# Pooling of the next image split between TensorE pixel sums with a ScalarE read and ScalarE sums, with a matching shift of squares between GpSimd and ScalarE

A Trainium2 kernel in raw Bass, reviewed for correctness before it was run.

## The reference

~~~python
import numpy as np
import jax
import jax.numpy as jnp
def _softmax(x, axis=-1):
    return jax.nn.softmax(x, axis=axis)
def _gelu(x):
    return jax.nn.gelu(x, approximate=True)
def _silu(x):
    return jax.nn.silu(x)
def _sigmoid(x):
    return jax.nn.sigmoid(x)
def _layernorm(x, axis=-1, eps=1e-05):
    m = jnp.mean(x, axis=axis, keepdims=True)
    v = jnp.var(x, axis=axis, keepdims=True)
    return (x - m) / jnp.sqrt(v + eps)
def _scatter_add(tgt, idx, src, axis=0):
    return tgt.at[idx].add(src)
def _segment_sum(src, seg, n):
    return jax.ops.segment_sum(src, seg, n)
kernel_name = 'mk_conv_seq_d2_conv_nchw192_r2_a106ce'
def setup_inputs(seed: int=0):
    np.random.seed(seed)
    _w = jnp.asarray
    def _rec_inputs():
        import jax
        import jax.numpy as jnp
        _gk = jax.random.key(seed)
        x = -4.65e-05 + 0.9999 * jax.random.normal(jax.random.fold_in(_gk, 1), (4, 96, 128, 128), jnp.float32)
        return x
    x = _rec_inputs()
    def _L0_conv_setup():
        import jax, jax.numpy as jnp
        import numpy as np
        DIM = 96
        K = 3
        RED = 4
        B, H, W = (4, 128, 128)
        EPS = 1e-05
        def _make_mask():
            m = np.ones((DIM, 1, K, K), np.float32)
            m[:, :, K // 2, K // 2:] = 0.0
            m[:, :, K // 2 + 1:] = 0.0
            return jnp.asarray(m)
        MASK = _make_mask()
        key = jax.random.key(seed)
        ks = jax.random.split(key, 4)
        r = DIM // RED
        return {'x': jax.random.normal(ks[0], (B, DIM, H, W), jnp.float32), 'w1': jax.random.normal(ks[1], (r, DIM), jnp.float32) * 0.05, 'gamma': jnp.ones((r,), jnp.float32), 'beta': jnp.zeros((r,), jnp.float32), 'running_mean': jnp.zeros((r,), jnp.float32), 'running_var': jnp.ones((r,), jnp.float32), 'w2': jax.random.normal(ks[2], (DIM * K * K, r), jnp.float32) * 0.05, 'b2': jnp.zeros((DIM * K * K,), jnp.float32), 'bias': jnp.zeros((DIM,), jnp.float32)}
    _L0_conv_all = _L0_conv_setup()
    _L0_conv_in = {k: v for k, v in _L0_conv_all.items() if k in ('w1', 'gamma', 'beta', 'running_mean', 'running_var', 'w2', 'b2', 'bias')}
    del _L0_conv_all
    def _L1_conv_setup():
        import jax, jax.numpy as jnp
        import numpy as np
        REPARAM_OFFSET = 2.0 ** (-18)
        PEDESTAL = REPARAM_OFFSET ** 2
        BETA_MIN = 1e-06
        BOUND_BETA = (BETA_MIN + PEDESTAL) ** 0.5
        BOUND_GAMMA = PEDESTAL ** 0.5
        INVERSE = False
        def _nn_init(v):
            return jnp.sqrt(jnp.maximum(v + PEDESTAL, PEDESTAL))
        def _nn_reparam(v, bound):
            return jnp.square(jnp.maximum(v, bound)) - PEDESTAL
        key = jax.random.key(seed)
        N, C, H, W = (4, 96, 128, 128)
        x = jax.random.normal(key, (N, C, H, W), dtype=jnp.float32)
        beta = _nn_init(jnp.ones((C,), dtype=jnp.float32))
        gamma = _nn_init(0.1 * jnp.eye(C, dtype=jnp.float32))
        return {'x': x, 'beta': beta, 'gamma': gamma}
    _L1_conv_all = _L1_conv_setup()
    _L1_conv_in = {k: v for k, v in _L1_conv_all.items() if k in ('beta', 'gamma')}
    del _L1_conv_all
    return {'x': x, 'L0_conv_w1': _L0_conv_in['w1'], 'L0_conv_gamma': _L0_conv_in['gamma'], 'L0_conv_beta': _L0_conv_in['beta'], 'L0_conv_running_mean': _L0_conv_in['running_mean'], 'L0_conv_running_var': _L0_conv_in['running_var'], 'L0_conv_w2': _L0_conv_in['w2'], 'L0_conv_b2': _L0_conv_in['b2'], 'L0_conv_bias': _L0_conv_in['bias'], 'L1_conv_beta': _L1_conv_in['beta'], 'L1_conv_gamma': _L1_conv_in['gamma']}
def reference(x, L0_conv_w1, L0_conv_gamma, L0_conv_beta, L0_conv_running_mean, L0_conv_running_var, L0_conv_w2, L0_conv_b2, L0_conv_bias, L1_conv_beta, L1_conv_gamma):
    import jax
    import jax.numpy as jnp
    def _L0_conv_ref(x, w1, gamma, beta, running_mean, running_var, w2, b2, bias):
        import jax, jax.numpy as jnp
        import numpy as np
        DIM = 96
        K = 3
        RED = 4
        B, H, W = (4, 128, 128)
        EPS = 1e-05
        def _make_mask():
            m = np.ones((DIM, 1, K, K), np.float32)
            m[:, :, K // 2, K // 2:] = 0.0
            m[:, :, K // 2 + 1:] = 0.0
            return jnp.asarray(m)
        MASK = _make_mask()
        b, c, h, w = x.shape
        pooled = x.mean(axis=(2, 3))
        t = pooled @ w1.T
        t = gamma * (t - running_mean) * jax.lax.rsqrt(running_var + EPS) + beta
        t = jax.nn.relu(t)
        wt = t @ w2.T + b2
        wt = wt.reshape(b * DIM, 1, K, K) * jnp.tile(MASK, (b, 1, 1, 1))
        out = jax.lax.conv_general_dilated(x.reshape(1, b * c, h, w), wt, window_strides=(1, 1), padding=((1, 1), (1, 1)), feature_group_count=b * DIM, dimension_numbers=('NCHW', 'OIHW', 'NCHW'))
        out = out + jnp.tile(bias, (b,))[None, :, None, None]
        return out.reshape(b, c, h, w)
    def _L1_conv_ref(x, beta, gamma):
        import jax, jax.numpy as jnp
        import numpy as np
        REPARAM_OFFSET = 2.0 ** (-18)
        PEDESTAL = REPARAM_OFFSET ** 2
        BETA_MIN = 1e-06
        BOUND_BETA = (BETA_MIN + PEDESTAL) ** 0.5
        BOUND_GAMMA = PEDESTAL ** 0.5
        INVERSE = False
        def _nn_init(v):
            return jnp.sqrt(jnp.maximum(v + PEDESTAL, PEDESTAL))
        def _nn_reparam(v, bound):
            return jnp.square(jnp.maximum(v, bound)) - PEDESTAL
        beta_eff = _nn_reparam(beta, BOUND_BETA)
        gamma_eff = _nn_reparam(gamma, BOUND_GAMMA)
        x2 = x * x
        denom_sq = jnp.einsum('nchw,ic->nihw', x2, gamma_eff)
        denom_sq = denom_sq + beta_eff[None, :, None, None]
        norm = jnp.sqrt(denom_sq) if INVERSE else jax.lax.rsqrt(denom_sq)
        return x * norm
    def _gn(v, G=32, eps=1e-05):
        B_, C_, H_, W_ = v.shape
        g = v.reshape(B_, G, C_ // G, H_, W_)
        m = jnp.mean(g, axis=(2, 3, 4), keepdims=True)
        s = jnp.var(g, axis=(2, 3, 4), keepdims=True)
        return ((g - m) / jnp.sqrt(s + eps)).reshape(v.shape)
    def _ln_c(v, eps=1e-06):
        m = jnp.mean(v, axis=1, keepdims=True)
        s = jnp.var(v, axis=1, keepdims=True)
        return (v - m) / jnp.sqrt(s + eps)
    def _ln_t(v, eps=1e-05):
        m = jnp.mean(v, axis=-1, keepdims=True)
        s = jnp.var(v, axis=-1, keepdims=True)
        return (v - m) / jnp.sqrt(s + eps)
    def _to_tokens(v):
        B_, C_, H_, W_ = v.shape
        return v.reshape(B_, C_, H_ * W_).transpose(0, 2, 1)
    def _from_tokens(t, like):
        B_, C_, H_, W_ = like.shape
        return t.transpose(0, 2, 1).reshape(B_, C_, H_, W_)
    x = _L0_conv_ref(x, L0_conv_w1, L0_conv_gamma, L0_conv_beta, L0_conv_running_mean, L0_conv_running_var, L0_conv_w2, L0_conv_b2, L0_conv_bias)
    x = _L1_conv_ref(x, L1_conv_beta, L1_conv_gamma)
    return x
_drawn_inputs = setup_inputs
def setup_inputs(seed=0):
    import zlib
    import numpy as np
    out = dict(_drawn_inputs(seed))
    spreads = {'L0_conv_gamma': (1.0, 0.6),
     'L0_conv_beta': (0.0, 0.1),
     'L0_conv_running_mean': (0.0, 0.1),
     'L0_conv_running_var': (1.0, 0.6),
     'L0_conv_b2': (0.0, 0.1),
     'L0_conv_bias': (0.0, 0.1),
     'L1_conv_beta': (1.0, 0.2)}
    factors = {'L0_conv_w1': 8.0, 'L1_conv_gamma': 5.155}
    for name, (base, spread) in spreads.items():
        noise = np.random.default_rng([zlib.crc32(name.encode()), seed]).standard_normal(out[name].shape)
        drawn = base * np.exp(spread * noise) if base else spread * noise
        out[name] = jnp.asarray(drawn.astype(out[name].dtype))
    for name, factor in factors.items():
        out[name] = (out[name] * factor).astype(out[name].dtype)
    return out
~~~

## The kernel before

This version passed the check below.

~~~python
from contextlib import ExitStack
import numpy as np
import concourse.bass as bass
from concourse import mybir
F32 = mybir.dt.float32
BF16 = mybir.dt.bfloat16
ALU = mybir.AluOpType
ACT = mybir.ActivationFunctionType
AX = mybir.AxisListType
BN_EPS = 1e-5
OFFSET = 2.0 ** -18
PEDESTAL = OFFSET ** 2
BETA_BOUND = (1e-6 + PEDESTAL) ** 0.5
GAMMA_BOUND = PEDESTAL ** 0.5
SLOTS = 3
QUARTERS = 4
UP_LEFT, UP, UP_RIGHT, LEFT = range(4)
TAPS = 4
TAP_ROW = {UP_LEFT: 0, UP: 0, UP_RIGHT: 0, LEFT: 1}
TAP_COL = {UP_LEFT: 0, UP: 1, UP_RIGHT: 2, LEFT: 0}
ACT_TAPS = ((UP,), (UP,), ())
PE_TAPS = ((), (), (UP, LEFT))
TAPS_UNIT = 3
FETCHES = (((0, 0), (0, 1), (0, 2)), ((1, 0), (1, 1), (1, 2)), ((2, 0), (2, 1), (2, 2), (3, 0)), ((3, 1), (3, 2)))
FETCH_FROM = 2
def conv_gdn(nc, x, par, biasrow, out, shape, widths):
    B, C, H, W = shape
    QR = H // QUARTERS
    CD = C // SLOTS
    P = C + CD
    ROWS = QR + 1
    UR = 8
    UNITS = QR // UR
    N = UR * W
    WP = W + 1
    BANK = 512
    G = P // TAPS
    BIAS_PARTS = 3
    CUT = QR // 2
    PIECES = [(h, s) for h in range(2) for s in range(SLOTS)]
    UNITS_ALL = B * UNITS
    BLOCKS = UNITS_ALL * SLOTS
    YS, WORKS = 9, 10
    DIAGONALS = [(s, tap) for s in range(SLOTS) for tap in PE_TAPS[s]]
    LOADS = 2 * 16
    LAST_PIECE = len(PIECES) - 1
    POOL_ON_ACT = ((0, "all", 0), (2, "all", 2), (4, "all", 4), (LAST_PIECE, "end", 6))
    POOL_ON_DVE = ((1, "all", 1), (3, "all", 3), (LAST_PIECE, "top", 5), (LAST_PIECE, "mid", 7))
    ACT_POOLS = len(POOL_ON_ACT)
    WAKING = 6
    LAST = BLOCKS - SLOTS
    ON_DVE = LAST - 1
    FOURTH = BLOCKS
    HALF = N // 2
    LAST_PARTS = ((LAST, 0, N), (LAST + 1, 0, N), (LAST + 2, 0, HALF), (LAST + 2, HALF, N), (FOURTH, 0, HALF), (FOURTH, HALF, N))
    assert P == 128 and N % BANK == 0
    ctx = ExitStack()
    with ctx:
        def sb(name, shape, dt=F32):
            return ctx.enter_context(nc.sbuf_tensor(name, shape, dt))
        def sem(name):
            return ctx.enter_context(nc.semaphore(name))
        ximg = sb("ximg", [P, 2, SLOTS, ROWS * WP])
        y = sb("y", [P, YS, N])
        work = sb("work", [P, WORKS, N])
        sqd = sb("sqd", [C, 2, N])
        pool_out = sb("pool_out", [P, (QR - CUT + 1) * WP], BF16)
        part = sb("part", [P, len(PIECES) + 2])
        taps = sb("taps", [P, 2 * SLOTS * TAPS])
        diag = sb("diag", [P, 2, len(DIAGONALS), P])
        ident = sb("ident", [P, P])
        hid = sb("hid", [P, TAPS])
        begun = sb("begun", [P, 1])
        bnw = sb("bnw", [P, 6])
        own_tap = sb("own_tap", [P, TAPS])
        beta_e = sb("beta_e", [P, SLOTS])
        gam_e = sb("gam_e", [C, C])
        par_s = sb("par_s", [P, par.shape[1]])
        w1r = sb("w1r", [P, SLOTS, TAPS, G])
        bias_f = sb("bias_f", [BIAS_PARTS * 32, 2, SLOTS * P])
        bias_b = sb("bias_b", [BIAS_PARTS * 32, SLOTS * P], BF16)
        bias_p = sb("bias_p", [BIAS_PARTS * 32, SLOTS, P], BF16)
        ones = sb("ones", [BIAS_PARTS * 32, BANK], BF16)
        warm = sb("warm", [P, 1])
        at = 0
        cols = {}
        for name, n in widths:
            cols[name] = par_s[:, at:at + n]
            at += n
        w1_s = cols["w1"].rearrange("p (s r) -> p s r", s=SLOTS)
        w2_s = cols["w2"].rearrange("p (s m) -> p s m", s=SLOTS)
        bias_s, bnp, beta_s, gam_s = cols["bias"], cols["bn"], cols["beta"], cols["gamma"][0:C]
        R = w1_s.shape[2]
        fourth = sqd[:, 1]
        psum = ctx.enter_context(nc.psum_tensor("psum", [P, SLOTS + 1, N], F32))
        par_loaded = sem("par_loaded")
        bias_loaded = sem("bias_loaded")
        x_loaded = [sem(f"x_loaded{i}") for i in range(len(PIECES))]
        warm_set = sem("warm_set")
        warmed = sem("warmed")
        bias_zeroed = sem("bias_zeroed")
        ident_zeroed = sem("ident_zeroed")
        ident_ready = sem("ident_ready")
        own_tap_written = sem("own_tap_written")
        var_ready = sem("var_ready")
        bn_root = sem("bn_root")
        const_step = sem("const_step")
        consts_ready = sem("consts_ready")
        bias_split = sem("bias_split")
        x_top = sem("x_top")
        sums_begun = sem("sums_begun")
        first_tap_ready = sem("first_tap_ready")
        first_tap_summed = sem("first_tap_summed")
        half_based = sem("half_based")
        pooled_act = sem("pooled_act")
        pooled_dve = sem("pooled_dve")
        hid_summed = sem("hid_summed")
        hid_begun = sem("hid_begun")
        hid_normed = sem("hid_normed")
        hid_ready = sem("hid_ready")
        taps_summed = sem("taps_summed")
        taps_ready = sem("taps_ready")
        diag_ready = sem("diag_ready")
        based_act = sem("based_act")
        based_pe = sem("based_pe")
        tap_added = sem("tap_added")
        convolved = sem("convolved")
        squared = sem("squared")
        squared_pool = sem("squared_pool")
        squared_fourth = sem("squared_fourth")
        d_moved = [sem(f"d_moved{i}") for i in range(2)]
        fourth_moved = [sem(f"fourth_moved{i}") for i in range(2)]
        summed = sem("summed")
        normed = sem("normed")
        scaled = sem("scaled")
        scaled_dve = sem("scaled_dve")
        stored = [sem(f"stored{i}") for i in range(WORKS)]
        def place(n):
            t, s = divmod(n, SLOTS)
            b, u = divmod(t, UNITS)
            return b, u, s
        def act_taps(n):
            return (UP,) if n >= LAST else ACT_TAPS[n % SLOTS]
        def pe_taps(n):
            return () if n >= LAST else PE_TAPS[n % SLOTS]
        def dve_taps(n):
            return [tap for tap in (UP_LEFT, LEFT, UP_RIGHT) if tap not in pe_taps(n)]
        def based(n):
            return sum(bool(act_taps(k)) for k in range(n + 1))
        def based_on_pe(n):
            return sum(bool(pe_taps(k)) for k in range(n + 1))
        def dve_adds(n):
            return sum(len(dve_taps(k)) - 1 for k in range(n + 1))
        def sums_pools(t):
            return t % UNITS < TAPS_UNIT and t // UNITS < B - 1
        def on_pool(n):
            t, s = divmod(n, SLOTS)
            return n < LAST and (s == 0 or s == 1 and sums_pools(t))
        def squares(n):
            return sum(on_pool(k) == on_pool(n) for k in range(n + 1))
        def sums(n):
            return psum[:, n % SLOTS]
        def den(n):
            k = {LAST - 2: 0, LAST: 0, LAST + 1: 1, LAST + 2: SLOTS, FOURTH: 2}.get(n, 1 if n % SLOTS == 1 else SLOTS)
            return psum[:, k]
        def wait_den_place(pe, n):
            if n == LAST - 2:
                pe.wait_ge(convolved, LAST + 1)
            elif n == LAST + 1:
                pe.wait_ge(convolved, LAST + 2)
            elif n == FOURTH:
                pe.wait_ge(convolved, BLOCKS + 1)
            elif n % SLOTS == 1 and n < LAST:
                pe.wait_ge(convolved, n + SLOTS + 1)
            elif n == LAST or n % SLOTS == 2:
                pe.wait_ge(normed, n - 1)
            elif n > 0:
                pe.wait_ge(normed, n)
        def d_count(t):
            return (t // 2 + 1) * 16 * SLOTS
        def img(b):
            return ximg[:, b % 2]
        def in_rows(ap):
            return ap.rearrange("p (r c) -> p r c", c=W)
        def tap_in(n, tap):
            b, u, s = place(n)
            rows = img(b)[:, s].rearrange("p (r c) -> p r c", c=WP)
            top, left = u * UR + TAP_ROW[tap], TAP_COL[tap]
            if left + W <= WP:
                return rows[:, top:top + UR, left:left + W]
            at = top * WP + left
            return img(b)[:, s, at:at + UR * WP].rearrange("p (r c) -> p r c", c=WP)[:, :, 0:W]
        def tap_w(b, s, tap):
            at = ((b % 2) * SLOTS + s) * TAPS + tap
            return taps[:, at:at + 1]
        def result(n):
            return y[:, n % YS]
        def held(n):
            return work[:, n % WORKS]
        def last_result(n):
            return fourth if n == FOURTH else result(n)[0:C]
        def hid_in(t):
            return sums(at(t, 2))[:, BANK:BANK + 1]
        def taps_in(t):
            return psum[:, SLOTS, BANK:BANK + SLOTS * TAPS]
        def first_hid_in():
            return psum[:, SLOTS, 0:1]
        def last_hid_in():
            return psum[:, 2, 0:1]
        def first_taps_in():
            return psum[:, 2, BANK:BANK + TAPS]
        def piece_rows(h):
            return (0, CUT) if h == 0 else (CUT, ROWS)
        def at(t, s):
            return t * SLOTS + s
        def loaded(i, b):
            return LOADS * (b + 1) - (LOADS // 2 if i == LAST_PIECE else 0)
        def load_rows(sp, b, s, top, end):
            i = PIECES.index((int(top >= CUT), s))
            landed = x_top if (b, i, top) == (0, LAST_PIECE, CUT) else x_loaded[i]
            rows = x[b, s, P * WP * top:P * WP * end].rearrange("(p f) -> p f", p=P)
            sp.dma_start(img(b)[:, s, top * WP:end * WP], rows).then_inc(landed, 16)
        def load_piece(sp, b, i):
            h, s = PIECES[i]
            r0, r1 = piece_rows(h)
            load_rows(sp, b, s, r0, r0 + UR)
            load_rows(sp, b, s, r0 + UR, r1)
        def load_second(sp, i):
            if i >= SLOTS:
                sp.wait_ge(convolved, i - SLOTS + 1)
            sp.wait_ge(x_loaded[i], loaded(i, 0))
            load_piece(sp, 1, i)
        def load_next(sp, b, u, s):
            last_user = (b * UNITS + u) * SLOTS + s
            sp.wait_ge(convolved, last_user + 1)
            i = PIECES.index((u // 2, s))
            sp.wait_ge(x_loaded[i], loaded(i, b + 1))
            load_rows(sp, b + 2, s, u * UR, (u + 1) * UR if u < UNITS - 1 else ROWS)
        def fetches(t):
            b, k = divmod(t - FETCH_FROM, UNITS)
            return [(b, u, s) for u, s in FETCHES[k]] if 0 <= b < B - 2 else []
        def store(sp, n):
            if not 0 <= n < LAST:
                return
            if n == ON_DVE:
                sp.wait_ge(scaled_dve, 1)
            else:
                sp.wait_ge(scaled, n + 1)
            sp.dma_start(out[n], held(n)).then_inc(stored[n % WORKS], 16)
        def move_fourth(sp, n, lo=0, hi=N):
            s = n - LAST
            sp.wait_ge(convolved, n + 2 if lo > 0 else n + 1)
            sp.wait_ge(summed, LAST - SLOTS)
            sp.dma_start(fourth[s * CD:(s + 1) * CD, lo:hi], result(n)[C:P, lo:hi]).then_inc(fourth_moved[int(lo > 0)], 16)
        def store_last(sp, k):
            n, lo, hi = LAST_PARTS[k]
            sp.wait_ge(scaled_dve, k + 2)
            sp.dma_start(out[n, 0:C, lo:hi], held(n)[0:C, lo:hi]).then_inc(stored[n % WORKS], 16)
        def stores(n):
            return 1 if n < LAST else sum(n == m for m, _, _ in LAST_PARTS)
        def wait_stored(engine, n):
            if n >= WORKS:
                engine.wait_ge(stored[n % WORKS], 16 * (n // WORKS))
        def wait_squared(engine, n):
            engine.wait_ge(squared_pool if on_pool(n) else squared, squares(n))
        def first_rows(i, part_of):
            r0, r1 = piece_rows(PIECES[i][0])
            mid, end = r0 + UR, r1 - UR // 2
            return {"all": (max(r0, 1), r1), "top": (r0, mid), "mid": (mid, end), "end": (end, r1)}[part_of]
        def pool_on_act(act, b, i, part_of, col, k):
            r0, r1 = first_rows(i, part_of)
            act.wait_ge(x_loaded[i], loaded(i, b))
            if k > 0:
                act.wait_ge(pooled_act, k)
            src = img(b)[:, PIECES[i][1], r0 * WP:r1 * WP]
            nc.scalar.activation(pool_out[:, 0:(r1 - r0) * WP], src, ACT.Copy,
                                 accum_out=part[:, col:col + 1]).then_inc(pooled_act, 1)
        def pool_next(act, t, k):
            b, u = divmod(t, UNITS)
            if b < B - 1 and u < TAPS_UNIT:
                i = 2 * u + k
                pool_on_act(act, b + 1, i, "all", i, ACT_POOLS + b * len(PIECES) + 2 * u + (1 - k))
        def pools_done(b):
            return ACT_POOLS + b * len(PIECES)
        def hidden(act, b, t):
            act.wait_ge(hid_summed, b + 1)
            nc.scalar.activation(bnw[:, 5:6], hid_in(t), ACT.Identity, bias=bnw[:, 1:2], scale=bnw[:, 0:1]).then_inc(hid_normed, 1)
            act.wait_ge(hid_normed, b + 1)
            nc.scalar.activation(hid[:, :], own_tap[:, :], ACT.Relu, scale=bnw[:, 5:6]).then_inc(hid_ready, 1)
        def read_taps(act, b, t):
            act.wait_ge(taps_summed, b + 1)
            half = SLOTS * TAPS
            nc.scalar.copy(taps[:, (b % 2) * half:(b % 2 + 1) * half], taps_in(t)).then_inc(taps_ready, 1)
            act.wait_ge(taps_ready, b + 1)
        def read_other_taps(act):
            act.wait_ge(taps_summed, 1)
            nc.scalar.copy(taps[:, TAPS:SLOTS * TAPS], taps_in(0)[:, TAPS:SLOTS * TAPS]).then_inc(taps_ready, 1)
            act.wait_ge(taps_ready, 1)
        def first_base_on_act(act):
            act.wait_ge(first_tap_ready, 1)
            nc.scalar.activation(in_rows(sums(0)[:, 0:HALF]), tap_in(0, UP)[:, 0:UR // 2], ACT.Identity,
                                 bias=bias_s[:, 0:1], scale=tap_w(0, 0, UP)).then_inc(based_act, 1)
        def diagonals(act, b):
            for k, (s, tap) in enumerate(DIAGONALS):
                nc.scalar.activation(diag[:, b % 2, k], ident[:, :], ACT.Copy, scale=tap_w(b, s, tap)).then_inc(diag_ready, 1)
        def wait_sums_place(engine, n):
            if n % SLOTS == 1 and n >= 2 * SLOTS:
                engine.wait_ge(normed, n - 2 * SLOTS + 1)
            elif n >= SLOTS:
                engine.wait_ge(convolved, n - SLOTS + 1)
        def base_on_act(act, n):
            if n >= BLOCKS or not act_taps(n):
                return
            b, u, s = place(n)
            wait_sums_place(act, n)
            nc.scalar.activation(in_rows(sums(n)), tap_in(n, UP), ACT.Identity,
                                 bias=bias_s[:, s:s + 1], scale=tap_w(b, s, UP)).then_inc(based_act, 1)
        def square(act, n):
            if not 0 <= n < LAST or on_pool(n):
                return
            act.wait_ge(convolved, n + 1)
            wait_stored(act, n)
            nc.scalar.activation(held(n), result(n), ACT.Square).then_inc(squared, 1)
        def move_d(act, n):
            if not 0 <= n < LAST:
                return
            t, s = divmod(n, SLOTS)
            wait_squared(act, n)
            if t >= 2:
                act.wait_ge(summed, (t - 2) * SLOTS + SLOTS)
            act.dma_start(sqd[s * CD:(s + 1) * CD, t % 2], held(n)[C:P]).then_inc(d_moved[t % 2], 16)
        def square_last(act, k):
            n, lo, hi = LAST_PARTS[k]
            act.wait_ge(convolved, n + 2 if lo > 0 else n + 1)
            wait_stored(act, n)
            nc.scalar.activation(held(n)[0:C, lo:hi], result(n)[0:C, lo:hi], ACT.Square).then_inc(squared, 1)
        def rsqrt(act, n):
            if not 0 <= n < LAST:
                return
            act.wait_ge(summed, n + 1)
            s = n % SLOTS
            nc.scalar.activation(held(n), den(n), ACT.Abs_reciprocal_sqrt, bias=beta_e[:, s:s + 1]).then_inc(normed, 1)
        def rsqrt_last(act, k):
            n, lo, hi = LAST_PARTS[k]
            act.wait_ge(summed, LAST + k + 1)
            nc.scalar.activation(held(n)[0:C, lo:hi], den(n)[0:C, lo:hi], ACT.Abs_reciprocal_sqrt,
                                 bias=beta_e[0:C, 0:1]).then_inc(normed, 1)
        def hidden_sum(to, s, col, first, last):
            return nc.tensor.matmul(to, w1r[:, s].rearrange("p t g -> p (t g)"), col, start=first, stop=last)
        def keep_awake(k):
            for _ in range(WAKING):
                nc.tensor.matmul(psum[:, k, 0:BANK], bias_p[:, 0], ones[:, :], start=True, stop=True)
        def first_hidden_sums(pe):
            rest = ((0, pooled_act, 1), (2, pooled_act, 2), (1, pooled_dve, 1), (3, pooled_dve, 2), (4, pooled_act, 3),
                    (LAST_PIECE, pooled_dve, 3))
            for k, (i, pooled, count) in enumerate(rest):
                pe.wait_ge(pooled, count)
                ins = hidden_sum(first_hid_in(), PIECES[i][1], part[:, i:i + 1], k == 0, k == len(rest) - 1)
                if k == 2:
                    keep_awake(2)
            ins.then_inc(sums_begun, 1)
            s = PIECES[LAST_PIECE][1]
            pe.wait_ge(pooled_act, ACT_POOLS)
            hidden_sum(last_hid_in(), s, part[:, 6:7], True, False)
            pe.wait_ge(pooled_dve, len(POOL_ON_DVE))
            hidden_sum(last_hid_in(), s, part[:, 7:8], False, True).then_inc(hid_summed, 1)
        def first_tap_sums(pe):
            pe.wait_ge(hid_ready, 1)
            nc.tensor.matmul(first_taps_in(), w2_s[:, 0], hid[:, :], start=True, stop=True).then_inc(first_tap_summed, 1)
            for s in range(1, SLOTS):
                ins = nc.tensor.matmul(taps_in(0)[:, s * TAPS:(s + 1) * TAPS], w2_s[:, s], hid[:, :], start=True, stop=True)
            ins.then_inc(taps_summed, 1)
        def hidden_sums(pe, b, t):
            pe.wait_ge(pooled_act, pools_done(b))
            wait_sums_place(pe, at(t, 2))
            for i, (_, s) in enumerate(PIECES):
                ins = hidden_sum(hid_in(t), s, part[:, i:i + 1], i == 0, i == LAST_PIECE)
            ins.then_inc(hid_summed, 1)
        def tap_sums(pe, b, t):
            pe.wait_ge(hid_ready, b + 1)
            pe.wait_ge(normed, at(t - 2, 2) + 1)
            for s in range(SLOTS):
                ins = nc.tensor.matmul(taps_in(t)[:, s * TAPS:(s + 1) * TAPS], w2_s[:, s], hid[:, :], start=True, stop=True)
            ins.then_inc(taps_summed, 1)
        def base_on_pe(pe, n, halves):
            if n >= BLOCKS or not pe_taps(n):
                return
            b, u, s = place(n)
            added = list(pe_taps(n))
            pe.wait_ge(diag_ready, (b + 1) * len(DIAGONALS))
            wait_sums_place(pe, n)
            if n < SLOTS:
                pe.wait_ge(first_tap_ready, 1)
            rows = BANK // W
            for j in halves:
                if j > 0 and u == TAPS_UNIT and b < B - 1:
                    pe.wait_ge(hid_normed, b + 2)
                dst = sums(n)[:, j * BANK:(j + 1) * BANK]
                nc.tensor.matmul(dst, bias_p[:, s], ones[:, :], start=True, stop=False)
                for tap in added:
                    ins = nc.tensor.matmul(in_rows(dst), diag[:, b % 2, DIAGONALS.index((s, tap))],
                                           tap_in(n, tap)[:, j * rows:(j + 1) * rows], start=False, stop=tap == added[-1])
            if j == N // BANK - 1:
                ins.then_inc(based_pe, 1)
        def denominators(pe, n):
            if not 0 <= n < LAST:
                return
            t, s = divmod(n, SLOTS)
            wait_squared(pe, n)
            pe.wait_ge(d_moved[t % 2], d_count(t))
            wait_den_place(pe, n)
            if n == 0:
                pe.wait_ge(taps_ready, 1)
            for j in range(0, N, BANK):
                for g in range(SLOTS):
                    own = slice(g * CD, (g + 1) * CD)
                    nc.tensor.matmul(den(n)[own, j:j + BANK], gam_e[:, own], held(n)[0:C, j:j + BANK], start=True, stop=True)
                ins = nc.tensor.matmul(den(n)[C:P, j:j + BANK], gam_e[:, s * CD:(s + 1) * CD],
                                       sqd[:, t % 2, j:j + BANK], start=True, stop=True)
            ins.then_inc(summed, 1)
        def denominators_last(pe, k):
            n, lo, hi = LAST_PARTS[k]
            if n == FOURTH:
                pe.wait_ge(squared_fourth, 2 if lo > 0 else 1)
            else:
                pe.wait_ge(squared, squares(LAST - 1) + k + 1)
            if lo == 0:
                wait_den_place(pe, n)
            for j in range(lo, hi, BANK):
                ins = nc.tensor.matmul(den(n)[0:C, j:j + BANK], gam_e[:, :], held(n)[0:C, j:j + BANK], start=True, stop=True)
            ins.then_inc(summed, 1)
        def pool_on_dve(dve, i, part_of, col):
            r0, r1 = first_rows(i, part_of)
            if part_of == "top":
                dve.wait_ge(x_top, 16)
            else:
                dve.wait_ge(x_loaded[i], loaded(i, 0))
            nc.vector.reduce_sum(part[:, col:col + 1], img(0)[:, PIECES[i][1], r0 * WP:r1 * WP], AX.X).then_inc(pooled_dve, 1)
        def begin_first_hidden(dve):
            dve.wait_ge(consts_ready, 1)
            dve.wait_ge(sums_begun, 1)
            nc.vector.tensor_scalar(begun[:, :], first_hid_in(), bnw[:, 0:1], bnw[:, 1:2], ALU.mult, ALU.add).then_inc(hid_begun, 1)
        def first_hidden(dve):
            dve.wait_ge(hid_summed, 1)
            dve.wait_ge(hid_begun, 1)
            nc.vector.scalar_tensor_tensor(out=bnw[:, 5:6], in0=last_hid_in(), scalar=bnw[:, 0:1], in1=begun[:, :],
                                           op0=ALU.mult, op1=ALU.add).then_inc(hid_normed, 1)
            dve.wait_ge(own_tap_written, TAPS + 1)
            dve.wait_ge(hid_normed, 1)
            nc.vector.tensor_scalar(hid[:, :], own_tap[:, :], bnw[:, 5:6], 0.0, ALU.mult, ALU.max).then_inc(hid_ready, 1)
        def first_base(dve):
            dve.wait_ge(first_tap_summed, 1)
            nc.vector.tensor_copy(taps[:, 0:TAPS], first_taps_in()).then_inc(first_tap_ready, 1)
            dve.wait_ge(first_tap_ready, 1)
            low = slice(HALF, N)
            nc.vector.tensor_scalar(in_rows(sums(0)[:, low]), tap_in(0, UP)[:, UR // 2:], tap_w(0, 0, UP), bias_s[:, 0:1],
                                    ALU.mult, ALU.add).then_inc(half_based, 1)
        def add_tap(n, tap, src, dst):
            b, u, s = place(n)
            return nc.vector.scalar_tensor_tensor(out=in_rows(dst), in0=tap_in(n, tap), scalar=tap_w(b, s, tap),
                                                  in1=in_rows(src), op0=ALU.mult, op1=ALU.add)
        def conv(dve, n):
            b, u, s = place(n)
            *first, last = dve_taps(n)
            if pe_taps(n):
                dve.wait_ge(based_pe, based_on_pe(n))
            else:
                dve.wait_ge(based_act, based(n))
            if n == 0:
                dve.wait_ge(half_based, 1)
            if n == 1 or b > 0 and (u, s) == (0, 0):
                dve.wait_ge(taps_ready, b + 1)
            for k, tap in enumerate(first):
                add_tap(n, tap, sums(n), sums(n)).then_inc(tap_added, 1)
                dve.wait_ge(tap_added, dve_adds(n) - len(first) + k + 1)
            if n >= YS:
                dve.wait_ge(scaled, n - YS + 1)
            if n < BLOCKS - 1:
                add_tap(n, last, sums(n), result(n)).then_inc(convolved, 1)
                return
            for lo in (0, HALF):
                part_of, r = slice(lo, lo + HALF), lo // W
                nc.vector.scalar_tensor_tensor(out=in_rows(result(n)[:, part_of]), in0=tap_in(n, last)[:, r:r + UR // 2],
                                               scalar=tap_w(b, s, last), in1=in_rows(sums(n)[:, part_of]),
                                               op0=ALU.mult, op1=ALU.add).then_inc(convolved, 1)
        def scale_on_dve(dve, n):
            dve.wait_ge(normed, n + 1)
            nc.vector.tensor_tensor(held(n), result(n), held(n), ALU.mult).then_inc(scaled_dve, 1)
        def scale_last(dve, k):
            n, lo, hi = LAST_PARTS[k]
            dve.wait_ge(normed, LAST + k + 1)
            part_of = held(n)[0:C, lo:hi]
            nc.vector.tensor_tensor(part_of, last_result(n)[:, lo:hi], part_of, ALU.mult).then_inc(scaled_dve, 1)
        def square_fourth(dve, k):
            n, lo, hi = LAST_PARTS[k]
            dve.wait_ge(fourth_moved[0], 16 * SLOTS)
            if lo > 0:
                dve.wait_ge(fourth_moved[1], 16)
            wait_stored(dve, n)
            nc.vector.tensor_tensor(held(n)[0:C, lo:hi], fourth[:, lo:hi], fourth[:, lo:hi], ALU.mult).then_inc(squared_fourth, 1)
        def square_on_pool(pool, n):
            if not 0 <= n < LAST or not on_pool(n):
                return
            pool.wait_ge(convolved, n + 1)
            wait_stored(pool, n)
            nc.gpsimd.tensor_tensor(held(n), result(n), result(n), ALU.mult).then_inc(squared_pool, 1)
        def scale(pool, n):
            if not 0 <= n < ON_DVE:
                return
            pool.wait_ge(normed, n + 1)
            nc.gpsimd.tensor_tensor(held(n), result(n), held(n), ALU.mult).then_inc(scaled, 1)
        block = ctx.enter_context(nc.Block())
        @block.sync
        def _(sp):
            for i in range(len(PIECES)):
                load_piece(sp, 0, i)
            for i in range(len(PIECES)):
                load_second(sp, i)
            for t in range(UNITS_ALL - 1):
                for b, u, s in fetches(t):
                    load_next(sp, b, u, s)
                store(sp, at(t - 2, 1))
                store(sp, at(t - 2, 2))
                store(sp, at(t - 1, 0))
            store(sp, LAST - 5)
            move_fourth(sp, LAST)
            store(sp, LAST - 4)
            move_fourth(sp, LAST + 1)
            store(sp, LAST - 3)
            move_fourth(sp, LAST + 2, 0, HALF)
            move_fourth(sp, LAST + 2, HALF, N)
            store(sp, LAST - 2)
            store(sp, LAST - 1)
            for k in range(len(LAST_PARTS)):
                store_last(sp, k)
            for k in range(WORKS):
                sp.wait_ge(stored[k], 16 * sum(stores(n) for n in range(k, FOURTH + 1, WORKS)))
        @block.scalar
        def _(act):
            act.dma_start(par_s[:, :], par[:, :]).then_inc(par_loaded, 16)
            act.wait_ge(bias_zeroed, 1)
            for i in range(BIAS_PARTS):
                act.dma_start(bias_f[32 * i:32 * i + 1, 0], biasrow[:, :]).then_inc(bias_loaded, 16)
            act.wait_ge(warm_set, 1)
            nc.scalar.activation(warm[:, :], warm[:, :], ACT.Abs_reciprocal_sqrt).then_inc(warmed, 1)
            act.wait_ge(var_ready, 1)
            nc.scalar.activation(bnw[:, 3:4], bnw[:, 2:3], ACT.Abs_reciprocal_sqrt).then_inc(bn_root, 1)
            for k, (i, part_of, col) in enumerate(POOL_ON_ACT):
                pool_on_act(act, 0, i, part_of, col, k)
            act.wait_ge(own_tap_written, TAPS + 1)
            act.wait_ge(consts_ready, 1)
            act.wait_ge(ident_ready, 1)
            first_base_on_act(act)
            read_other_taps(act)
            diagonals(act, 0)
            for t in range(UNITS_ALL - 1):
                b, u = divmod(t, UNITS)
                chain = u == TAPS_UNIT and b < B - 1
                rsqrt(act, at(t - 2, 1))
                square(act, at(t - 1, 2))
                move_d(act, at(t - 1, 1))
                move_d(act, at(t - 1, 2))
                base_on_act(act, at(t, 1))
                rsqrt(act, at(t - 2, 2))
                if chain:
                    hidden(act, b + 1, t)
                    read_taps(act, b + 1, t)
                    diagonals(act, b + 1)
                base_on_act(act, at(t + 1, 0))
                pool_next(act, t, 1)
                rsqrt(act, at(t - 1, 0))
                move_d(act, at(t, 0))
                pool_next(act, t, 0)
                square(act, at(t, 1))
            rsqrt(act, LAST - 5)
            square(act, LAST - 1)
            move_d(act, LAST - 2)
            move_d(act, LAST - 1)
            base_on_act(act, LAST + 1)
            rsqrt(act, LAST - 4)
            base_on_act(act, LAST + 2)
            square_last(act, 0)
            rsqrt(act, LAST - 3)
            square_last(act, 1)
            rsqrt(act, LAST - 2)
            rsqrt(act, LAST - 1)
            square_last(act, 2)
            square_last(act, 3)
            for k in range(len(LAST_PARTS)):
                rsqrt_last(act, k)
        @block.tensor
        def _(pe):
            pe.wait_ge(consts_ready, 1)
            pe.wait_ge(bias_split, 1)
            first_hidden_sums(pe)
            first_tap_sums(pe)
            keep_awake(SLOTS)
            for t in range(UNITS_ALL):
                b, u = divmod(t, UNITS)
                chain = u == TAPS_UNIT and b < B - 1
                denominators(pe, at(t - 2, 2))
                if chain:
                    hidden_sums(pe, b + 1, t)
                if t == 1:
                    pe.wait_ge(convolved, SLOTS)
                    keep_awake(SLOTS)
                base_on_pe(pe, at(t, 2), (0,))
                if chain:
                    tap_sums(pe, b + 1, t)
                base_on_pe(pe, at(t, 2), (1,))
                if chain:
                    pe.wait_ge(taps_ready, b + 2)
                denominators(pe, at(t - 1, 0))
                denominators(pe, at(t - 1, 1))
            denominators(pe, LAST - 1)
            for k in range(len(LAST_PARTS)):
                denominators_last(pe, k)
        @block.vector
        def _(dve):
            nc.vector.memset(warm[:, :], 1.0).then_inc(warm_set, 1)
            nc.vector.memset(w1r[:, :], 0.0)
            nc.vector.memset(ones[:, :], 1.0)
            nc.vector.memset(bias_f[:, :], 0.0).then_inc(bias_zeroed, 1)
            dve.wait_ge(par_loaded, 16)
            nc.vector.tensor_scalar(bnw[:, 2:3], bnp[:, 3:4], BN_EPS, None, ALU.add).then_inc(var_ready, 1)
            step = [0]
            def chained(ins):
                step[0] += 1
                ins.then_inc(const_step, 1)
                dve.wait_ge(const_step, step[0])
            chained(nc.vector.tensor_scalar(gam_s, gam_s, GAMMA_BOUND, None, ALU.max))
            chained(nc.vector.tensor_tensor(gam_e[:, :], gam_s, gam_s, ALU.mult))
            chained(nc.vector.tensor_scalar(gam_e[:, :], gam_e[:, :], PEDESTAL, None, ALU.subtract))
            chained(nc.vector.tensor_scalar(beta_s, beta_s, BETA_BOUND, None, ALU.max))
            chained(nc.vector.tensor_tensor(beta_e[:, :], beta_s, beta_s, ALU.mult))
            chained(nc.vector.tensor_scalar(beta_e[:, :], beta_e[:, :], PEDESTAL, None, ALU.subtract))
            for t in range(TAPS):
                chained(nc.vector.tensor_copy(w1r[:, :, t, 0:R], w1_s))
            dve.wait_ge(bn_root, 1)
            v, r, q = bnw[:, 2:3], bnw[:, 3:4], bnw[:, 4:5]
            for _ in range(2):
                chained(nc.vector.tensor_tensor(q, r, r, ALU.mult))
                chained(nc.vector.tensor_tensor(q, q, v, ALU.mult))
                chained(nc.vector.tensor_scalar(q, q, -0.5, 1.5, ALU.mult, ALU.add))
                chained(nc.vector.tensor_tensor(r, r, q, ALU.mult))
            chained(nc.vector.tensor_tensor(r, r, bnp[:, 0:1], ALU.mult))
            chained(nc.vector.tensor_tensor(q, r, bnp[:, 2:3], ALU.mult))
            chained(nc.vector.tensor_tensor(bnw[:, 1:2], bnp[:, 1:2], q, ALU.subtract))
            nc.vector.tensor_scalar(bnw[:, 0:1], r, 1.0 / (H * W), None, ALU.mult).then_inc(consts_ready, 1)
            dve.wait_ge(bias_loaded, 16 * BIAS_PARTS)
            b_at, rest, part_b = bias_f[:, 0], bias_f[:, 1], bias_b[:, :]
            for i in range(BIAS_PARTS):
                chained(nc.vector.tensor_copy(part_b, b_at))
                row = slice(32 * i, 32 * i + 32)
                ins = nc.vector.tensor_copy(bias_p[row].rearrange("p s m -> p (s m)"), bias_b[row])
                if i < BIAS_PARTS - 1:
                    chained(ins)
                    chained(nc.vector.tensor_tensor(rest, b_at, part_b, ALU.subtract))
                    chained(nc.vector.tensor_copy(b_at, rest))
            ins.then_inc(bias_split, 1)
            for i, part_of, col in POOL_ON_DVE:
                if part_of == "mid":
                    begin_first_hidden(dve)
                pool_on_dve(dve, i, part_of, col)
            first_hidden(dve)
            first_base(dve)
            for n in range(BLOCKS):
                conv(dve, n)
            scale_on_dve(dve, ON_DVE)
            scale_last(dve, 0)
            square_fourth(dve, 4)
            square_fourth(dve, 5)
            for k in range(1, len(LAST_PARTS)):
                scale_last(dve, k)
        @block.gpsimd
        def _(pool):
            nc.gpsimd.memset(ident[:, :], 0.0).then_inc(ident_zeroed, 1)
            nc.gpsimd.memset(own_tap[:, :], 0.0).then_inc(own_tap_written, 1)
            for t in range(TAPS):
                pool.wait_ge(own_tap_written, t + 1)
                nc.gpsimd.memset(own_tap[t * G:(t + 1) * G, t:t + 1], 1.0).then_inc(own_tap_written, 1)
            pool.wait_ge(own_tap_written, TAPS + 1)
            pool.wait_ge(ident_zeroed, 1)
            nc.gpsimd.affine_select(out=ident[:, :], in_=ident[:, :], compare_op=ALU.not_equal, fill=1.0, base=0,
                                    pattern=[[-1, P]], channel_multiplier=1).then_inc(ident_ready, 1)
            for t in range(UNITS_ALL):
                scale(pool, at(t - 2, 1))
                scale(pool, at(t - 2, 2))
                square_on_pool(pool, at(t, 0))
                square_on_pool(pool, at(t, 1))
                scale(pool, at(t - 1, 0))
            scale(pool, LAST - 2)
def kernel(x, L0_conv_w1, L0_conv_gamma, L0_conv_beta, L0_conv_running_mean, L0_conv_running_var, L0_conv_w2,
           L0_conv_b2, L0_conv_bias, L1_conv_beta, L1_conv_gamma):
    import concourse.bacc as bacc
    from concourse.bass_utils import run_bass_kernel_spmd
    w1t, w2, gammat = np.asarray(L0_conv_w1).T, np.asarray(L0_conv_w2), np.asarray(L1_conv_gamma).T
    C, R = w1t.shape
    CD, G, taps = C // SLOTS, 128 // TAPS, w2.reshape(C, -1, R)
    def by_slots(a):
        return np.stack([np.concatenate([a, a[s * CD:(s + 1) * CD]]) for s in range(SLOTS)], 1)
    w2_rows = np.zeros((TAPS, G, C), np.float32)
    w2_rows[:, :R] = taps[:, :TAPS].transpose(1, 2, 0)
    w2_rows[:, R] = np.asarray(L0_conv_b2).reshape(C, -1)[:, :TAPS].T
    bn = np.zeros((TAPS, G, 4), np.float32)
    for i, a in enumerate((L0_conv_gamma, L0_conv_beta, L0_conv_running_mean, L0_conv_running_var)):
        bn[:, :R, i] = np.asarray(a)
    bn[:, R, 1] = 1.0
    bias = by_slots(np.asarray(L0_conv_bias).reshape(-1, 1))
    fields = {
        "w1": by_slots(w1t).reshape(128, -1),
        "w2": by_slots(w2_rows.reshape(128, C).T).transpose(2, 1, 0).reshape(128, -1),
        "bias": bias.reshape(128, SLOTS),
        "bn": bn.reshape(128, 4),
        "beta": by_slots(np.asarray(L1_conv_beta).reshape(-1, 1)).reshape(128, SLOTS),
        "gamma": np.pad(gammat, ((0, CD), (0, 0))),
    }
    rows = np.pad(np.asarray(x), ((0, 0), (0, 0), (1, 0), (1, 0)))
    B, _, H, W = x.shape
    QR, UR = H // QUARTERS, 8
    slots = [np.concatenate([rows[:, :, s * QR:s * QR + QR + 1], rows[:, s * CD:(s + 1) * CD, SLOTS * QR:]], 1)
             for s in range(SLOTS)]
    chunks = [np.stack([a[:, :, r:r + UR + (r + UR == QR)].reshape(B, -1) for a in slots], 1) for r in range(0, QR, UR)]
    arrays = {
        "x": np.ascontiguousarray(np.concatenate(chunks, 2)),
        "par": np.ascontiguousarray(np.concatenate(list(fields.values()), 1)),
        "biasrow": np.ascontiguousarray(bias.reshape(128, SLOTS).T.reshape(1, -1)),
    }
    nc = bacc.Bacc("TRN2", target_bir_lowering=False, num_devices=1)
    aps = {n: nc.dram_tensor(f"in_{n}", a.shape, F32, kind="ExternalInput").ap() for n, a in arrays.items()}
    units = QR // UR
    blocks = B * units * SLOTS
    out = nc.dram_tensor("out_y", (blocks + 1, 128, UR * W), F32, kind="ExternalOutput").ap()
    conv_gdn(nc, out=out, shape=x.shape, widths=[(name, a.shape[1]) for name, a in fields.items()], **aps)
    r = run_bass_kernel_spmd(nc, [{f"in_{n}": a for n, a in arrays.items()}], core_ids=[0])
    made = r.results[0]["out_y"]
    held = made[:blocks].reshape(B, units, SLOTS, 128, UR, W)
    y = np.empty((B, C, QUARTERS, units, UR, W), np.float32)
    for s in range(SLOTS):
        y[:, :, s] = held[:, :, s, :C].transpose(0, 2, 1, 3, 4)
        y[:, s * CD:(s + 1) * CD, SLOTS] = held[:, :, s, C:].transpose(0, 2, 1, 3, 4)
    y[B - 1, :, SLOTS, units - 1] = made[blocks, :C].reshape(C, UR, W)
    return y.reshape(x.shape)
~~~

## The change

The change takes half of the next image's pooling off ScalarE. For pieces 0, 2 and 4, TensorE multiplies the pixels by `w1r[:, s, 0, :]` into the four 32-partition quadrants of a free PSUM bank. ScalarE then adds up only 512 columns with `accum_out`, and a `fold` matrix of stacked identities joins the four quadrants inside the hidden sums. With ScalarE lighter, GpSimd takes the extra square only in units 0 and 2.

~~~diff
--- before.py
+++ after.py
@@ -20,8 +20,9 @@
 TAP_COL = {UP_LEFT: 0, UP: 1, UP_RIGHT: 2, LEFT: 0}
 ACT_TAPS = ((UP,), (UP,), ())
 PE_TAPS = ((), (), (UP, LEFT))
 TAPS_UNIT = 3
+POOL_SQUARES_IN = (0, 2)
 FETCHES = (((0, 0), (0, 1), (0, 2)), ((1, 0), (1, 1), (1, 2)), ((2, 0), (2, 1), (2, 2), (3, 0)), ((3, 1), (3, 2)))
 FETCH_FROM = 2
 def conv_gdn(nc, x, par, biasrow, out, shape, widths):
     B, C, H, W = shape
@@ -68,8 +69,9 @@
         part = sb("part", [P, len(PIECES) + 2])
         taps = sb("taps", [P, 2 * SLOTS * TAPS])
         diag = sb("diag", [P, 2, len(DIAGONALS), P])
         ident = sb("ident", [P, P])
+        fold = sb("fold", [P, TAPS, G])
         hid = sb("hid", [P, TAPS])
         begun = sb("begun", [P, 1])
         bnw = sb("bnw", [P, 6])
         own_tap = sb("own_tap", [P, TAPS])
@@ -100,8 +102,9 @@
         warmed = sem("warmed")
         bias_zeroed = sem("bias_zeroed")
         ident_zeroed = sem("ident_zeroed")
         ident_ready = sem("ident_ready")
+        fold_step = sem("fold_step")
         own_tap_written = sem("own_tap_written")
         var_ready = sem("var_ready")
         bn_root = sem("bn_root")
         const_step = sem("const_step")
@@ -113,8 +116,10 @@
         first_tap_summed = sem("first_tap_summed")
         half_based = sem("half_based")
         pooled_act = sem("pooled_act")
         pooled_dve = sem("pooled_dve")
+        pixels_summed = sem("pixels_summed")
+        pixels_read = sem("pixels_read")
         hid_summed = sem("hid_summed")
         hid_begun = sem("hid_begun")
         hid_normed = sem("hid_normed")
         hid_ready = sem("hid_ready")
@@ -151,9 +156,9 @@
             return sum(bool(pe_taps(k)) for k in range(n + 1))
         def dve_adds(n):
             return sum(len(dve_taps(k)) - 1 for k in range(n + 1))
         def sums_pools(t):
-            return t % UNITS < TAPS_UNIT and t // UNITS < B - 1
+            return t % UNITS in POOL_SQUARES_IN and t // UNITS < B - 1
         def on_pool(n):
             t, s = divmod(n, SLOTS)
             return n < LAST and (s == 0 or s == 1 and sums_pools(t))
         def squares(n):
@@ -200,8 +205,10 @@
         def last_result(n):
             return fourth if n == FOURTH else result(n)[0:C]
         def hid_in(t):
             return sums(at(t, 2))[:, BANK:BANK + 1]
+        def pixels_in(t):
+            return sums(at(t, 2))[:, BANK:2 * BANK]
         def taps_in(t):
             return psum[:, SLOTS, BANK:BANK + SLOTS * TAPS]
         def first_hid_in():
             return psum[:, SLOTS, 0:1]
@@ -274,15 +281,24 @@
                 act.wait_ge(pooled_act, k)
             src = img(b)[:, PIECES[i][1], r0 * WP:r1 * WP]
             nc.scalar.activation(pool_out[:, 0:(r1 - r0) * WP], src, ACT.Copy,
                                  accum_out=part[:, col:col + 1]).then_inc(pooled_act, 1)
-        def pool_next(act, t, k):
-            b, u = divmod(t, UNITS)
-            if b < B - 1 and u < TAPS_UNIT:
-                i = 2 * u + k
-                pool_on_act(act, b + 1, i, "all", i, ACT_POOLS + b * len(PIECES) + 2 * u + (1 - k))
+        def sums_next(t):
+            return t % UNITS < TAPS_UNIT and t // UNITS < B - 1
+        def next_sums(t):
+            return sum(sums_next(k) for k in range(t + 1))
+        def pool_next(act, t):
+            if sums_next(t):
+                b, u = divmod(t, UNITS)
+                i = 2 * u + 1
+                pool_on_act(act, b + 1, i, "all", i, ACT_POOLS + next_sums(t) - 1)
+        def read_pixels(act, t):
+            if sums_next(t):
+                i = 2 * (t % UNITS)
+                act.wait_ge(pixels_summed, next_sums(t))
+                nc.scalar.activation(pool_out[:, 0:BANK], pixels_in(t), ACT.Copy, accum_out=part[:, i:i + 1]).then_inc(pixels_read, 1)
         def pools_done(b):
-            return ACT_POOLS + b * len(PIECES)
+            return ACT_POOLS + b * TAPS_UNIT
         def hidden(act, b, t):
             act.wait_ge(hid_summed, b + 1)
             nc.scalar.activation(bnw[:, 5:6], hid_in(t), ACT.Identity, bias=bnw[:, 1:2], scale=bnw[:, 0:1]).then_inc(hid_normed, 1)
             act.wait_ge(hid_normed, b + 1)
@@ -371,12 +387,44 @@
                 ins = nc.tensor.matmul(taps_in(0)[:, s * TAPS:(s + 1) * TAPS], w2_s[:, s], hid[:, :], start=True, stop=True)
             ins.then_inc(taps_summed, 1)
         def hidden_sums(pe, b, t):
             pe.wait_ge(pooled_act, pools_done(b))
+            pe.wait_ge(pixels_read, b * TAPS_UNIT)
             wait_sums_place(pe, at(t, 2))
             for i, (_, s) in enumerate(PIECES):
-                ins = hidden_sum(hid_in(t), s, part[:, i:i + 1], i == 0, i == LAST_PIECE)
+                if i % 2 == 0:
+                    ins = nc.tensor.matmul(hid_in(t), fold[:, :, :].rearrange("p t g -> p (t g)"), part[:, i:i + 1],
+                                           start=i == 0, stop=False)
+                else:
+                    ins = hidden_sum(hid_in(t), s, part[:, i:i + 1], False, i == LAST_PIECE)
             ins.then_inc(hid_summed, 1)
+        def sum_pixels(pe, t):
+            if not sums_next(t):
+                return
+            b, u = divmod(t, UNITS)
+            h, s = PIECES[2 * u]
+            r0, r1 = first_rows(2 * u, "all")
+            pe.wait_ge(x_loaded[2 * u], loaded(2 * u, b + 1))
+            if t == 0:
+                pe.wait_ge(first_tap_ready, 1)
+                pe.wait_ge(fold_step, 2 * (TAPS - 1))
+            wait_sums_place(pe, at(t, 2))
+            rows = img(b + 1)[:, s].rearrange("p (r c) -> p r c", c=WP)
+            weights = w1r[:, s, 0, :]
+            per = BANK // W
+            for g in range(TAPS):
+                to = pixels_in(t)[g * G:(g + 1) * G]
+                top = r0 + g * per
+                end = min(top + per, r1)
+                over = g == 0 and r1 - r0 > TAPS * per
+                full = (end - top) * W
+                ins = nc.tensor.matmul(in_rows(to[:, 0:full]), weights, rows[:, top:end, 1:WP], start=True, stop=not over)
+                if over:
+                    ins = nc.tensor.matmul(to[:, 0:W], weights, rows[:, r1 - 1, 1:WP], start=False, stop=True)
+                if full < BANK:
+                    none = rows[:, r0, 0:1].broadcast_to([P, BANK - full])
+                    ins = nc.tensor.matmul(to[:, full:BANK], weights, none, start=True, stop=True)
+            ins.then_inc(pixels_summed, 1)
         def tap_sums(pe, b, t):
             pe.wait_ge(hid_ready, b + 1)
             pe.wait_ge(normed, at(t - 2, 2) + 1)
             for s in range(SLOTS):
@@ -394,8 +442,10 @@
             rows = BANK // W
             for j in halves:
                 if j > 0 and u == TAPS_UNIT and b < B - 1:
                     pe.wait_ge(hid_normed, b + 2)
+                if j > 0 and sums_next(n // SLOTS):
+                    pe.wait_ge(pixels_read, next_sums(n // SLOTS))
                 dst = sums(n)[:, j * BANK:(j + 1) * BANK]
                 nc.tensor.matmul(dst, bias_p[:, s], ones[:, :], start=True, stop=False)
                 for tap in added:
                     ins = nc.tensor.matmul(in_rows(dst), diag[:, b % 2, DIAGONALS.index((s, tap))],
@@ -560,18 +610,18 @@
                 square(act, at(t - 1, 2))
                 move_d(act, at(t - 1, 1))
                 move_d(act, at(t - 1, 2))
                 base_on_act(act, at(t, 1))
+                read_pixels(act, t)
                 rsqrt(act, at(t - 2, 2))
                 if chain:
                     hidden(act, b + 1, t)
                     read_taps(act, b + 1, t)
                     diagonals(act, b + 1)
                 base_on_act(act, at(t + 1, 0))
-                pool_next(act, t, 1)
                 rsqrt(act, at(t - 1, 0))
                 move_d(act, at(t, 0))
-                pool_next(act, t, 0)
+                pool_next(act, t)
                 square(act, at(t, 1))
             rsqrt(act, LAST - 5)
             square(act, LAST - 1)
             move_d(act, LAST - 2)
@@ -603,8 +653,9 @@
                     hidden_sums(pe, b + 1, t)
                 if t == 1:
                     pe.wait_ge(convolved, SLOTS)
                     keep_awake(SLOTS)
+                sum_pixels(pe, t)
                 base_on_pe(pe, at(t, 2), (0,))
                 if chain:
                     tap_sums(pe, b + 1, t)
                 base_on_pe(pe, at(t, 2), (1,))
@@ -682,8 +733,17 @@
             pool.wait_ge(own_tap_written, TAPS + 1)
             pool.wait_ge(ident_zeroed, 1)
             nc.gpsimd.affine_select(out=ident[:, :], in_=ident[:, :], compare_op=ALU.not_equal, fill=1.0, base=0,
                                     pattern=[[-1, P]], channel_multiplier=1).then_inc(ident_ready, 1)
+            pool.wait_ge(ident_ready, 1)
+            parts = ident[:, :].rearrange("p (t g) -> p t g", g=G)
+            nc.gpsimd.tensor_tensor(fold[:, 0], parts[:, 0], parts[:, 1], ALU.add).then_inc(fold_step, 1)
+            for t in range(2, TAPS):
+                pool.wait_ge(fold_step, t - 1)
+                nc.gpsimd.tensor_tensor(fold[:, 0], fold[:, 0], parts[:, t], ALU.add).then_inc(fold_step, 1)
+            pool.wait_ge(fold_step, TAPS - 1)
+            for t in range(1, TAPS):
+                nc.gpsimd.tensor_copy(fold[:, t], fold[:, 0]).then_inc(fold_step, 1)
             for t in range(UNITS_ALL):
                 scale(pool, at(t - 2, 1))
                 scale(pool, at(t - 2, 2))
                 square_on_pool(pool, at(t, 0))
~~~

## The check

The check is the build for the chip, then a run in the instruction-level simulator with its race detector on. The run must end, and the outputs must be finite and agree with the reference within bounds. The ways it can end:

A. it passes
B. a data race: two accesses to the same memory (SBUF, PSUM or DRAM) that nothing orders, a PSUM bank conflict among them
C. a semaphore race: a wait that different increments can meet, or an increment or clear that is not ordered with a wait and can change what the wait sees
D. deadlock or hang: instructions wait on each other for ever, whether the build finds the cycle, the simulator stops, or the run times out
E. NaN or inf turns up in an output or on the way
F. wrong values: finite, but they differ from the reference by more than the check allows
G. a read of memory that was never written or still holds another tile's data, or an access out of bounds
H. the build refuses the kernel: no space, an operand or instruction that the hardware rules do not allow, or a check of the builder such as low-precision accumulation
I. the chip stops the program with an error

## The review, before the run

Sizes: UNITS=4, BLOCKS=48, BANK=512, G=32, P=128. New pixel sums run at t = 0–2, 4–6 and 8–10.

**Arithmetic, safe.** Pieces 0 and 2 cover rows 1..15, so the groups take 4+4+4+3 rows. The last 128 columns of group 3 are filled from `rows[:, r0, 0:1]`, a zero pad. Piece 4 covers rows 16..32, 17 rows, and the `over` matmul adds row 32. `fold[p, t, g]` is 1 where p mod 32 = g, so all four tap copies of the hidden vector receive the sum of the quadrants. Columns beyond R in `w1r` are zero.

**PSUM, safe.** `pixels_in(t)` is the upper bank of place 2.
- Each group writes its own quadrant, so a `start=True` clears no other group's bits. The second `start=True` in group 3 clears bits, not data.
- The previous user is closed by `wait_sums_place(pe, at(t, 2))`, and at t=0 by `first_tap_ready`.
- The bank is reused only after `pe.wait_ge(pixels_read, next_sums(n // SLOTS))`. The j=0 half lies in another bank.
- All 128×512 elements are written before ScalarE reads. The `over` group stops on only 128 of its columns, a small doubt.

**Counts, safe.**
- `fold_step` reaches 1+2+3 = 6 = `2 * (TAPS - 1)`.
- `pooled_act` reaches 4+3b = `pools_done(b)`.
- `pixels_read` reaches 3b before `hidden_sums`.
- `squares(n)` follows the new `on_pool`, and ScalarE still issues its squares in block order.

**Image buffers and progress, safe.** The `x_loaded` targets of pieces 0 to 4 are 64, 96 and 128 for images 1 to 3. The next load on the same semaphore waits for that value first. At t=6 TensorE needs a load issued in SP iteration 5, which depends only on earlier blocks. ScalarE waits for `sum_pixels(t)`, whose inputs come from ScalarE iteration t-1 or earlier, so there is no cycle. `fold` adds 512 bytes to about 200 KiB.

**Least trusted: `pool_out`.** It is the discard output of two kinds of ScalarE instruction. `pool_on_act` still waits `pooled_act`, which orders pool against pool. `read_pixels` writes `pool_out[:, 0:BANK]` and increments `pixels_read`, but no ScalarE instruction waits on that semaphore. Order must therefore come indirectly.

- `pool_next(t-1)` to `read_pixels(t)`: `move_d(act, at(t - 1, 2))` waits for `squared` from a square issued after that pool. It is ordered. At t=0 the `first_tap_ready` chain orders it after the first pools.
- `read_pixels(t)` to `pool_next(t)`, t≥1: `rsqrt(act, at(t - 1, 0))` waits for `summed`. TensorE raises that after its own `pixels_read` wait. It is ordered.
- `read_pixels(0)` to `pool_next(0)`: both rsqrt calls return early on negative blocks. What remains is `convolved >= 1` in `base_on_act(3)`, `squared_pool >= 1` in `move_d(0)`, `x_loaded[1] >= 64` and `pooled_act >= 4`. Block 0's convolution needs only `first_base_on_act` and `half_based`. The load of piece 1 needs only the first image's load. `pooled_act` reached 4 before the loop. None of these follows `read_pixels(0)`.

So at t=0 two ScalarE writes overlap in `pool_out[:, 0:512]` with only program order between them. The values are discarded, so the result would still be right. The older code does not treat program order as enough. Its `if k > 0: act.wait_ge(pooled_act, k)` exists solely for this buffer. `base_on_act` also waits for ScalarE's own `normed`, and GpSimd waits between its `own_tap` memsets. That points to a detector that wants a semaphore for same-engine conflicts outside TensorE. If it accepts in-order writes by one engine, the version should pass.

Smaller doubts: the `broadcast_to` moving operand, and the partly stopped accumulation group.

Chances: A 31%, B 57%, C 1%, D 2%, E 1%, F 2%, G 2%, H 3%, I 1%.

Forecast: B.

## The result

The version failed with a data race.

~~~text
RaceCondition: Single-core race (core 0)
WRITE(pool_out) without proper synchronization with prior op WRITE(pool_out) which is Activation instruction #16, but this WRITE is only synchronized with Activation instructions through #12.
Prior Instruction I-315 : ACT Activation wait:S[pixels_summed]>=1 out=[dt.bfloat16@pool_out_set:[[2193, 128], [1, 512]], dt.float32@part_set:[[8, 128], [1, 1]]] in=[dt.float32@psum_set+2560:[[4096, 128], [1, 512]], 0, 1, 0] func=ActivationFunctionType.Copy  update:S[pixels_read]++1
Current Instruction I-322 : ACT Activation wait:S[pooled_act]>=4 out=[dt.bfloat16@pool_out_set:[[2193, 128], [1, 1935]], dt.float32@part_set+1:[[8, 128], [1, 1]]] in=[dt.float32@ximg_set+17157:[[25542, 128], [1, 1935]], 0, 1, 0] func=ActivationFunctionType.Copy  update:S[pooled_act]++1
~~~

## The repair

A later version passed the same check. Against the failing version:

~~~diff
--- before.py
+++ after.py
@@ -290,11 +290,13 @@
             if sums_next(t):
                 b, u = divmod(t, UNITS)
                 i = 2 * u + 1
+                act.wait_ge(pixels_read, next_sums(t))
                 pool_on_act(act, b + 1, i, "all", i, ACT_POOLS + next_sums(t) - 1)
         def read_pixels(act, t):
             if sums_next(t):
                 i = 2 * (t % UNITS)
                 act.wait_ge(pixels_summed, next_sums(t))
+                act.wait_ge(pooled_act, ACT_POOLS + next_sums(t) - 1)
                 nc.scalar.activation(pool_out[:, 0:BANK], pixels_in(t), ACT.Copy, accum_out=part[:, i:i + 1]).then_inc(pixels_read, 1)
         def pools_done(b):
             return ACT_POOLS + b * TAPS_UNIT
~~~

## Which parts matter

Each of these was run through the same check:

- only the part of the repair at lines 293 to 293 (from `pool_on_act(act, b + 1, i, "all", i, ACT_POOLS + next_sums(t) - 1)`) of the failing version: passed the check
- only the part of the repair at lines 298 to 298 (from `nc.scalar.activation(pool_out[:, 0:BANK], pixels_in(t), ACT.Copy, accu`) of the failing version: failed with a data race, as before

## Why

**The fault.** `pool_out` is the discard output of two kinds of ScalarE instruction, and the change gives them separate counters. `pool_on_act` orders itself only against other pools, with `act.wait_ge(pooled_act, k)`. The new `read_pixels` writes `pool_out[:, 0:BANK]` and ends in `.then_inc(pixels_read, 1)`. In the failing version only TensorE waits on `pixels_read`, in `hidden_sums` and `base_on_pe`. Before the change every writer of the buffer counted on `pooled_act`, so one wait covered them all.

**The trip, from the operands.**
- The prior instruction reads `psum_set+2560`. Place 2 starts at 2·1024 = 2048, and `pixels_in` adds `BANK` = 512. It writes column 0 of `part` and waits for `pixels_summed` ≥ 1, so it is `read_pixels` at t=0.
- The current instruction reads `ximg_set+17157`. One slot holds 33·129 = 4257 elements, so image 1, slot 1, row 1 starts at 3·4257 + 4257 + 129 = 17157. Its length is 15·129 = 1935 and it writes `part_set+1`. It is `pool_next` at t=0, with k = 4+1−1 = 4, which is the `pooled_act` ≥ 4 in the message.

Both write the first 512 elements of `pool_out` on every partition.

**Why nothing orders them.** In code order ScalarE issues `read_pixels(0)`, skips `rsqrt` on a negative block, issues `base_on_act` for block 3, skips a second `rsqrt`, issues `move_d(0)`, then the pool. The waits on that path are:
- `convolved` ≥ 1;
- `squared_pool` ≥ 1;
- `x_loaded[1]` ≥ 64;
- `pooled_act` ≥ 4, which the four first pools met before the loop.

None of these needs `read_pixels(0)` to have completed.

The numbers in the message fit. If the four DMA starts on ScalarE are counted with its activations, `read_pixels(0)` is #16. #12 is then the copy in `read_other_taps`, the last one whose completion ScalarE had waited for, by `act.wait_ge(taps_ready, 1)`. This counting is a reconstruction; the operand addresses identify the pair without it.

From t=1 the code orders the same pair by another route. `rsqrt(act, at(t - 1, 0))` waits for `summed`, which TensorE raises after `pe.wait_ge(pixels_read, next_sums(n // SLOTS))`. At t=0 that `rsqrt` returns early.

**The repair.** `act.wait_ge(pixels_read, next_sums(t))` ahead of `pool_on_act` is the cure, and alone it passed. `pixels_read` rises when the pixel read completes, so the pool's write now starts after the other write has ended. That is a real ordering, not a silenced message.

`act.wait_ge(pooled_act, ACT_POOLS + next_sums(t) - 1)` in `read_pixels` guards the opposite direction, pool then pixel read. Alone it failed as before, so it has nothing to do with this fault. That direction was already ordered. At t=0 `pixels_summed` follows TensorE's wait for all four first pools. At t=1 and t=2, and likewise for later images, `move_d` for block (t−1, 2) waits for a `square` that ScalarE issues after the pool.

**Not settled.** The failing run stopped at the first pair, so without the added wait the later trips of this pair are safe by reading the code only. A wait at t=0 alone was not run.

## On a chip

Probably no wrong values: no printed code reads `pool_out`, the two instructions put their sums in different columns of `part`, and `hidden_sums` waits for both counters before it reads them. The Trainium skill's page "ScalarE: Activation LUTs" says that back-to-back ACTIVATEs overlap in time; here `base_on_act` for block 3 is issued between the two, so whether the writes would meet is not known, but the bytes they contest are discarded. This rests on the code and that page; nothing was run on a chip.

## The review in hindsight

The review was right, and it named the buffer, the two instructions and the trip. The deciding step was treating "`read_pixels(0)` to `pool_next(0)`" separately from t≥1. At t=0 it saw that "both rsqrt calls return early on negative blocks" and listed the waits that remain, none of which follows `read_pixels(0)`. The message confirms that pair by its operand addresses.

Its claim that the reverse direction is ordered also held: the repair line for that direction was not needed.

The main open question was whether the detector accepts writes in program order on one engine, and the 31% for passing came from there. The review answered it from the code, citing the existing `if k > 0: act.wait_ge(pooled_act, k)` between pools on the same engine. That was the right evidence.

## What to carry to other kernels

When a new instruction starts writing a shared scratch buffer, list every writer and check that each is ordered after the others, directly by a wait on the semaphore they raise or indirectly. A counter that covered all writers before the change need not cover one that counts elsewhere. This holds for discard outputs and for two instructions on ScalarE, since the race detector here did not accept program order between them. Trace the first trip by itself: calls that return early there can take away the indirect wait that orders all later trips.
